# A change to a kernel

A Trainium2 kernel in Tile. Each change is traced through the code before it is run; then its result is given, and at the end why.

## The inputs

From the reference program:

~~~python
kernel_name = 'mk_hybrid_d1_jaxref_r4_f88e99'
~~~

The reference program's inputs, by name, type and shape:

~~~text
L0_attn_a_x: float32 [8, 1024, 256]
L0_attn_a_ln_w: float32 [256]
L0_attn_a_ln_b: float32 [256]
L0_attn_a_Wq: float32 [256, 256]
L0_attn_a_Wk: float32 [256, 256]
L0_attn_a_Wv: float32 [256, 512]
L0_attn_a_Wg: float32 [256, 512]
L0_attn_a_g_norm_w: float32 [128]
L0_attn_a_Wo: float32 [512, 256]
L0_attn_b_wq: float32 [256, 256]
L0_attn_b_bq: float32 [256]
L0_attn_b_wk: float32 [256, 256]
L0_attn_b_bk: float32 [256]
L0_attn_b_wv: float32 [256, 256]
L0_attn_b_bv: float32 [256]
L0_attn_b_wo: float32 [256, 256]
L0_attn_b_bo: float32 [256]
L0_attn_b_rel_bias: float32 [32, 16]
L0_ffn_W_r: float32 [256, 256]
L0_ffn_W_k: float32 [256, 256]
L0_ffn_W_v: float32 [256, 256]
L0_ffn_mu_r: float32 [256]
L0_ffn_mu_k: float32 [256]
~~~

## The kernel

This version passes the check below. Parts that the changes do not touch are left out, as marked.

~~~python
from contextlib import ExitStack
import numpy as np
import concourse.bass as bass
import concourse.tile as tile
from concourse import mybir
from concourse._compat import with_exitstack
F32 = mybir.dt.float32
BF16 = mybir.dt.bfloat16
AF = mybir.ActivationFunctionType
ALU = mybir.AluOpType
AX = mybir.AxisListType
PSUM = bass.MemoryType.PSUM
DRAM = bass.MemoryType.DRAM
P = 128
B, T, D = 8, 1024, 256
NT = T // P
ND = D // P
HALF = 512
EPS = 1e-5
RH, RDK, RDV = 4, 64, 128
AH, AHD = 16, 16
NG = 4
NPAIR = AH // 2
NBUCK, MAXDIST = 32, 128
Q_PARTS, K_PARTS = (0, 0, 1, 1, 0, 2), (0, 1, 0, 1, 2, 0)
N_STEP = NT - 2
NC, CT = 4, 2 * P
VW = AHD + 1
LEAD = 3
BESIDE = 12.5
ROW_SHIFT = 6 * AHD
ROW_STEP = ROW_SHIFT + 2
ROWS = ROW_STEP + 3 * N_STEP
NSTAT = ROWS - ROW_SHIFT
NU = 3 * P - 1
_C = {}
# ... lines 37 to 42 left out
NCONST = _at
def constants():
    f = np.float32
    c = np.zeros((P, NCONST), f)
    def put(name, a):
        c[:, _C[name][0] : _C[name][1]] = a.reshape(P, -1)
# ... lines 49 to 67 left out
    stat = np.zeros((2, NSTAT, T), f)
# ... lines 69 to 71 left out
        for part in range(3):
# ... lines 73 to 75 left out
    far = np.zeros((NSTAT, 4), f)
    far[0:2, 3] = 1.0
    for s in range(N_STEP):
        for part in range(3):
# ... lines 80 to 85 left out
    bucket = np.maximum(np.where(n < half, n, np.minimum(large, NBUCK - 1)), 0)
    assert (bucket[n >= P] == NBUCK - 1).all()
    hot = np.zeros((NBUCK, NU), f)
    hot[bucket, np.arange(NU)] += 1.0
    hot[0] -= 1.0
    return {"c_main": c, "c_stat": stat, "c_far": far, "c_hot": hot}
def laid_out(inp):
    a = {k: np.asarray(v) for k, v in inp.items()}
    out = {"x": a["L0_attn_a_x"]}
    for k in ("Wq", "Wk", "Wv", "Wg", "Wo"):
        out["a_" + k] = a["L0_attn_a_" + k]
    chan = lambda v: v.reshape(ND, P).T
    out["a_ln"] = np.stack([chan(a["L0_attn_a_ln_w"]), chan(a["L0_attn_a_ln_b"])], axis=1)
    out["a_gn"] = a["L0_attn_a_g_norm_w"].reshape(P, 1)
    for k in ("W_r", "W_k", "W_v"):
        out["f_" + k] = a["L0_ffn_" + k].T
    out["f_mu"] = np.stack([chan(a["L0_ffn_mu_r"]), chan(a["L0_ffn_mu_k"])], axis=1)
    for k in ("wq", "wk", "wv", "wo"):
        out["b_" + k] = a["L0_attn_b_" + k].T
    out["b_bqk"] = np.stack([chan(a["L0_attn_b_bq"]), chan(a["L0_attn_b_bk"])], axis=1)
    out["b_bv"] = chan(a["L0_attn_b_bv"])
    out["b_bo"] = a["L0_attn_b_bo"].reshape(1, D)
    out["b_rel"] = a["L0_attn_b_rel_bias"]
    out.update(constants())
    return {k: np.ascontiguousarray(v) for k, v in out.items()}
@with_exitstack
def layer_kernel(ctx: ExitStack, tc: tile.TileContext, ap: dict, out: bass.AP):
# ... lines 113 to 120 left out
    cpool = ctx.enter_context(tc.tile_pool(name="const", bufs=1))
    psum = ctx.enter_context(tc.tile_pool(name="psum", bufs=2, space=PSUM))
    dram = ctx.enter_context(tc.tile_pool(name="dram", bufs=1, space=DRAM))
    def const(shape, name, dt=F32):
        return cpool.tile(shape, dt, tag=name, name=name)
    def bank(tag, name, bufs):
        return psum.tile([P, HALF], F32, tag=tag, name=name, bufs=bufs)
    def misc(name):
        return bank("m", name, 2)
    def mm(o, lhsT, rhs, start=True, stop=True):
        nc.tensor.matmul(o, lhsT, rhs, start=start, stop=stop)
    cm = const([P, NCONST], "cm")
    nc.scalar.dma_start(cm, ap["c_main"])
    def part(name):
        return cm[:, _C[name][0] : _C[name][1]]
    ident, mask = part("ident"), part("mask")
# ... lines 137 to 148 left out
    wo_a = const([P, RH, D], "wo_a")
    nc.scalar.dma_start(wo_a, ap["a_Wo"].rearrange("(h p) n -> p h n", p=P))
    gn = const([P, 1], "gn")
    nc.scalar.dma_start(gn, ap["a_gn"])
    nc.vector.tensor_scalar(wo_a, wo_a, gn, 0.5, ALU.mult, ALU.mult)
    mu = const([P, 2, ND], "mu")
    nc.sync.dma_start(mu, ap["f_mu"])
    wf = {}
    for k in ("W_r", "W_k", "W_v"):
        wf[k] = const([P, ND, D], k)
        nc.sync.dma_start(wf[k], ap["f_" + k].rearrange("(c p) n -> p c n", p=P))
    nc.vector.tensor_scalar(wf["W_v"], wf["W_v"], 0.5, None, ALU.mult)
    wb = {}
    for k in ("wq", "wk", "wv", "wo"):
        wb[k] = const([P, ND, D], "b" + k)
        nc.sync.dma_start(wb[k], ap["b_" + k].rearrange("(c p) n -> p c n", p=P))
    bqk = const([P, 2, ND], "bqk")
    nc.sync.dma_start(bqk, ap["b_bqk"])
    nc.vector.tensor_scalar(wb["wq"], wb["wq"], AHD**-0.5, None, ALU.mult)
    nc.vector.tensor_scalar(bqk[:, 0, :], bqk[:, 0, :], AHD**-0.5, None, ALU.mult)
    gcb = const([P, RH // 2, RDV], "gcb")
    nc.vector.memset(gcb, 1.0)
    for pr in range(RH // 2):
        nc.vector.tensor_scalar(gcb[:, pr, :], gcb[:, pr, :], gc[:, pr : pr + 1], None, ALU.mult)
    qblks = [const([P, RH // 2, 2, P], f"qblk{i}") for i in range(2)]
# ... lines 174 to 181 left out
    for t in vst:
        nc.gpsimd.memset(t[:, :, :, AHD:VW], 1.0)
    acc = psum.tile([P, HALF], F32, tag="acc", name="acc", bufs=1)
    nc.vector.memset(acc, 0.0)
    stk = [
        [dram.tile([AH, ROWS, T], BF16, name=f"stk{i}{s}", tag=f"stk{i}{s}") for s in range(2)]
        for i in range(2)
    ]
    vd = [dram.tile([NG, NT, P, 4 * VW], F32, name=f"vd{i}", tag=f"vd{i}") for i in range(2)]
    xd = [dram.tile([T, D], F32, name=f"xd{i}", tag=f"xd{i}") for i in range(3)]
    ud = dram.tile([AH, NU], F32, name="ud", tag="ud")
    bo = const([P, D], "bo")
    with tc.tile_pool(name="setup", bufs=1) as sp:
        rel = sp.tile([NBUCK, AH], F32, name="rel")
        nc.gpsimd.dma_start(rel, ap["b_rel"])
        hot = sp.tile([NBUCK, NU], F32, name="hot")
        nc.gpsimd.dma_start(hot, ap["c_hot"])
        ups = misc("ups")
        mm(ups[:AH, :NU], rel, hot)
        usb = sp.tile([AH, NU], F32, name="usb")
        nc.vector.tensor_copy(usb, ups[:AH, :NU])
        nc.gpsimd.dma_start(ud, usb)
        bv, bo1 = sp.tile([P, ND], F32, name="bv"), sp.tile([1, D], F32, name="bo1")
        nc.gpsimd.dma_start(bv, ap["b_bv"])
        nc.gpsimd.dma_start(bo1, ap["b_bo"])
        bps = misc("bps")
        for c in range(ND):
            mm(bps[0:1, :D], bv[:, c : c + 1], wb["wo"][:, c], c == 0, c == ND - 1)
        nc.vector.tensor_tensor(bo1, bo1, bps[0:1, :D], ALU.add)
        bod = dram.tile([1, D], F32, name="bod")
        nc.gpsimd.dma_start(bod, bo1)
        nc.gpsimd.dma_start(
            bo, bass.AP(tensor=bod.tensor, offset=bod.offset, ap=[[0, P], [1, D]])
        )
        stat = sp.tile([NSTAT, 2, T], F32, name="stat")
        nc.sync.dma_start(stat, ap["c_stat"].rearrange("s r t -> r s t"))
        far = sp.tile([NSTAT, 4], F32, name="far")
        nc.sync.dma_start(far, ap["c_far"])
        d31 = sp.tile([NSTAT, AH], F32, name="d31")
        d0 = sp.tile([NSTAT, AH], F32, name="d0")
        nc.gpsimd.dma_start(d31, ap["b_rel"][NBUCK - 1].partition_broadcast(NSTAT))
        nc.gpsimd.dma_start(d0, ap["b_rel"][0].partition_broadcast(NSTAT))
        nc.vector.tensor_tensor(d31, d31, d0, ALU.subtract)
        fac = sp.tile([NSTAT, AH], F32, name="fac")
        nc.vector.tensor_scalar(fac, d31, 0.0, far[:, 3:4], ALU.mult, ALU.add)
        for part in range(3):
            db = sp.tile([NSTAT, AH], BF16, name=f"db{part}")
            nc.vector.tensor_copy(db, d31)
            nc.vector.tensor_tensor(d31, d31, db, ALU.subtract)
            nc.vector.scalar_tensor_tensor(fac, db, far[:, part : part + 1], fac, ALU.mult, ALU.add)
        qr = sp.tile([NSTAT, T], BF16, name="qr")
        nc.vector.tensor_copy(qr, stat[:, 0])
        for h in range(AH):
            kr = sp.tile([NSTAT, T], BF16, name="kr", tag="kr", bufs=2)
            nc.vector.tensor_scalar(kr, stat[:, 1], fac[:, h : h + 1], None, ALU.mult)
            for i in range(2):
                nc.sync.dma_start(stk[i][0][h, ROW_SHIFT:, :], qr)
                nc.sync.dma_start(stk[i][1][h, ROW_SHIFT:, :], kr)
    work = ctx.enter_context(tc.tile_pool(name="work", bufs=2))
    def small(shape, name, bufs=2, dt=F32):
        return work.tile(shape, dt, tag=name, name=name, bufs=bufs)
    def tile2k(tag, bufs=1):
        return work.tile([P, HALF], F32, tag=tag, name=tag, bufs=bufs)
    def rstd(a, var, n, scale, eps, name):
        nc.gpsimd.tensor_scalar(a, var, scale, eps, ALU.mult, ALU.add)
        y = small([P, n], name + "_y")
        nc.gpsimd.tensor_tensor(y, a, mhalf[:, :n], ALU.pow)
        t = small([P, n], name + "_t", 1)
        nc.gpsimd.tensor_tensor(t, y, y, ALU.mult)
        nc.gpsimd.tensor_tensor(t, t, a, ALU.mult)
        nc.gpsimd.tensor_scalar(t, t, -0.5, 1.5, ALU.mult, ALU.add)
        nc.gpsimd.tensor_tensor(y, y, t, ALU.mult)
        return y
    def stats(xc, name):
        st = small([P, 2, 6], name + "_st", 1)
        mv = small([P, 2, 2], name + "_mv")
        for n in range(2):
            nc.vector.bn_stats(st[:, n, :], xc[:, n, :])
            nc.vector.bn_aggr(mv[:, n, :], st[:, n, :])
        a = small([P, 2], name + "_a", 1)
        return mv, rstd(a, mv[:, :, 1], 2, 1.0, EPS, name)
    def turned(src, ps):
        p4 = ps.rearrange("p (c n t) -> p c n t", c=ND, n=2)
        for i in range(2):
            for c in range(ND):
                nc.tensor.transpose(p4[:, c, i, :], src[:, i, c * P : (c + 1) * P], ident)
        return ps.rearrange("p (c t) -> p c t", c=ND)
    def normed(xc, mv, rs):
        z = small([P, 2, D], "z", 2)
        for n in range(2):
            nc.vector.tensor_scalar(
                z[:, n], xc[:, n], mv[:, n, 0:1], rs[:, n : n + 1], ALU.subtract, ALU.mult
            )
        return z
    def rows_in(ap2, c):
        return ap2[c * CT : (c + 1) * CT, :].rearrange("(n p) d -> p n d", p=P)
    xc = {}
    def retention(b):
        def rbank(name):
            return bank("r", name, 1)
        norms = {}
        def prepare(c):
            t = work.tile([P, 2, D], F32, tag="xc", name="xc", bufs=4)
            nc.sync.dma_start(t, rows_in(x[b], c))
            xc[b, c] = t
            mv, rs1 = stats(t, "a")
            v2, a2 = small([P, 2], "a_v2"), small([P, 2], "a_a2")
            nc.gpsimd.tensor_tensor(v2, mv[:, :, 1], rs1, ALU.mult)
            nc.gpsimd.tensor_tensor(v2, v2, rs1, ALU.mult)
            rs2 = rstd(a2, v2, 2, 1.0, EPS, "a2")
            rz = small([P, 2], "a_rz")
            nc.gpsimd.tensor_tensor(rz, rs1, rs2, ALU.mult)
            s1, m1 = small([P, 2], "a_s1"), small([P, 2], "a_m1")
            nc.gpsimd.tensor_scalar(s1, rs1, 1.0, 1.0, ALU.mult, ALU.add)
            nc.gpsimd.tensor_tensor(m1, mv[:, :, 0], rs1, ALU.mult)
            norms[c] = mv, rz, s1, m1
        def turn(c):
            mv, rz, s1, m1 = norms.pop(c)
            t = xc[b, c]
            z = normed(t, mv, rz)
            for n in range(2):
                nc.vector.tensor_scalar(
                    t[:, n], t[:, n], s1[:, n : n + 1], m1[:, n : n + 1], ALU.mult, ALU.subtract
                )
            ps = turned(z, rbank("ntp"))
            nT = work.tile([P, ND, CT], F32, tag="nT", name="nT", bufs=1)
            for c in range(ND):
                nc.scalar.activation(
                    nT[:, c], ps[:, c], AF.Identity,
                    scale=ln[:, 0, c : c + 1], bias=ln[:, 1, c : c + 1],
                )
            return nT
        nTs, tas, vss, gss = {}, {}, {}, {}
        def project(n, w, name):
            ps = rbank(name)
            for c in range(ND):
                mm(ps, nTs[n // 2][:, c, (n % 2) * P : (n % 2 + 1) * P], w[:, c],
                   c == 0, c == ND - 1)
            return ps
        def queries_keys(n):
            qps = project(n, wqk.rearrange("p c s n -> p c (s n)"), "qps")
            q4 = qps.rearrange("p (h s d) -> p h s d", s=2, d=32)
            ta, tb = tile2k("ta", 2), tile2k("tb")
            nc.vector.tensor_tensor(
                ta.rearrange("p (g d) -> p g d", d=32), qps.rearrange("p (g d) -> p g d", d=32),
                cos[:, n, :].unsqueeze(1).to_broadcast([P, 16, 32]), ALU.mult,
            )
            sn = sin[:, n, :].unsqueeze(1).to_broadcast([P, 8, 32])
            a4 = ta.rearrange("p (h s d) -> p h s d", s=2, d=32)
            b4 = tb.rearrange("p (h s d) -> p h s d", s=2, d=32)
            for s in range(2):
                nc.vector.tensor_tensor(b4[:, :, s, :], q4[:, :, 1 - s, :], sn, ALU.mult)
            for s, op in ((0, ALU.subtract), (1, ALU.add)):
                nc.gpsimd.tensor_tensor(a4[:, :, s, :], a4[:, :, s, :], b4[:, :, s, :], op)
            ah = ta.rearrange("p (h d) -> p h d", d=RDK)
            nc.gpsimd.tensor_tensor(
                ah, ah, dec.unsqueeze(2).to_broadcast([P, 2 * RH, RDK]), ALU.mult
            )
            tas[n] = ta
        def values(n):
            vps = project(n, wv_a, "vps")
            vss[n] = tile2k("vs", 2)
            nc.scalar.copy(vss[n], vps)
        def gates(n):
            gps = project(n, wg_a, "gps")
            gs, eg = tile2k("gs", 2), tile2k("eg")
            nc.scalar.activation(eg, gps, AF.Tanh, scale=0.5)
            nc.vector.scalar_tensor_tensor(gs, eg, 1.0, gps, ALU.add, ALU.mult)
            gss[n] = gs
        S = None
        prepare(0)
        yield 0.1
        nTs[0] = turn(0)
        yield 1
        queries_keys(0)
        yield 8
# ... lines 358 to 361 left out
        yield 8
        for n in range(NT):
            more = n + 1 < NT
            ta, vs, gs = tas.pop(n), vss.pop(n), gss.pop(n)
            tps = rbank("tps").rearrange("p (k t) -> p k t", k=4)
            for k in range(4):
                nc.tensor.transpose(tps[:, k, :], ta[:, k * P : (k + 1) * P], ident)
            qb = qblks[n % 2]
            for hh in range(2):
                r = slice(hh * RDK, (hh + 1) * RDK)
                nc.scalar.copy(qb[r, :, hh, :], tps[r, 0:2, :])
            kT = small([P, 2, P], "kT")
            nc.scalar.copy(kT, tps[:, 2:4, :])
            yield 2
            if more:
                if n % 2 == 1:
                    nTs[n // 2 + 1] = turn(n // 2 + 1)
                    yield 2
                queries_keys(n + 1)
                yield 8
            aps = rbank("aps")
            for pr in range(2):
                mm(aps[:, pr * 256 : (pr + 1) * 256], kT[:, pr, :],
                   qb[:, pr].rearrange("p h t -> p (h t)"))
            at = tile2k("at")
            nc.vector.tensor_tensor(
                at.rearrange("p (h t) -> p h t", h=RH), aps.rearrange("p (h t) -> p h t", h=RH),
                mask.unsqueeze(1).to_broadcast([P, RH, P]), ALU.mult,
            )
            yield 4
            if more:
                values(n + 1)
                yield 8
            ops = rbank("ops")
            for h in range(RH):
                o = ops[:, h * RDV : (h + 1) * RDV]
                mm(o, at[:, h * P : (h + 1) * P], vs[:, h * RDV : (h + 1) * RDV], True, S is None)
                if S is not None:
                    mm(o, qb[:, h // 2, h % 2, :], S[:, h // 2, :], False, True)
# ... lines 401 to 409 left out
            g3 = gs.rearrange("p (h v) -> p h v", h=RH)
            nc.gpsimd.tensor_tensor(g3, g3, rr.unsqueeze(2).to_broadcast([P, RH, RDV]), ALU.mult)
            yield 8
            if more:
                sps = rbank("sps").rearrange("p (r h v) -> p r h v", r=2, h=2)
                for pr in range(2):
                    mm(sps[:, pr].rearrange("p h v -> p (h v)"),
                       ta[:, 256 + pr * P : 256 + (pr + 1) * P], vs[:, pr * 256 : (pr + 1) * 256])
                S2 = small([P, RH // 2, RDV], "S", 3)
                for hh in range(2):
                    r = slice(hh * RDK, (hh + 1) * RDK)
                    if S is None:
                        nc.vector.tensor_tensor(S2[r], gcb[r], sps[r, :, hh, :], ALU.mult)
                    else:
# ... lines 424 to 426 left out
                S = S2
                yield 4
                gates(n + 1)
                if n % 2 == 0 and n // 2 + 2 < NC:
                    prepare(n // 2 + 2)
                yield 8
            gtp = rbank("gtp")
            for h in range(RH):
                nc.tensor.transpose(
                    gtp[:, h * P : (h + 1) * P], gs[:, h * RDV : (h + 1) * RDV], ident
                )
            gT = tile2k("gT")
            nc.scalar.copy(gT, gtp)
            yield 2
            wps = rbank("wps")
            for h in range(RH):
                mm(wps[:, :D], gT[:, h * P : (h + 1) * P], wo_a[:, h, :], h == 0, h == RH - 1)
            xn = xc[b, n // 2][:, n % 2, :]
            nc.vector.tensor_tensor(xn, xn, wps[:, :D], ALU.add)
            if n % 2 == 1:
                done.add(("r", b, n // 2))
            yield 8
    def ffn_chunk(xt, carry, name):
        mv, rs = stats(xt, name)
        yield 0.1
        ps = turned(normed(xt, mv, rs), misc("ftp"))
        zT = work.tile([P, ND, CT + 1], F32, tag="zT", name="zT", bufs=2)
        if carry[0] is None:
            nc.gpsimd.memset(zT[:, :, 0:1], 0.0)
        else:
            nc.gpsimd.tensor_copy(zT[:, :, 0:1], carry[0])
        nc.scalar.copy(zT[:, :, 1 : CT + 1], ps)
        carry[0] = small([P, ND, 1], name + "_last")
        nc.gpsimd.tensor_copy(carry[0], zT[:, :, CT : CT + 1])
        prev, cur = zT[:, :, 0:CT], zT[:, :, 1 : CT + 1]
        xk = work.tile([P, ND, CT], F32, tag="xk", name="xk", bufs=2)
        xr = work.tile([P, ND, CT], F32, tag="xr", name="xr", bufs=2)
        nc.gpsimd.tensor_tensor(xk, cur, prev, ALU.subtract)
        for c in range(ND):
            nc.vector.scalar_tensor_tensor(
                xr[:, c], xk[:, c], mu[:, 0, c : c + 1], prev[:, c], ALU.mult, ALU.add
            )
            nc.scalar.activation(xk[:, c], xk[:, c], AF.Copy, scale=mu[:, 1, c : c + 1])
        nc.gpsimd.tensor_tensor(xk, xk, prev, ALU.add)
        yield 2
        kps = misc("kps").rearrange("p (d t) -> p d t", d=ND)
        for d in range(ND):
            for c in range(ND):
                mm(kps[:, d], wf["W_k"][:, c, d * P : (d + 1) * P], xk[:, c], c == 0, c == ND - 1)
        ka = work.tile([P, ND, CT], F32, tag="ka", name="ka", bufs=2)
        nc.scalar.activation(ka, kps, AF.Relu)
        nc.gpsimd.tensor_tensor(ka, ka, ka, ALU.mult)
        yield 8
        def to_tokens(src, w, name):
            ps = misc(name)
            for i in range(2):
                for c in range(ND):
                    mm(ps[:, i * D : (i + 1) * D], src[:, c, i * P : (i + 1) * P], w[:, c],
                       c == 0, c == ND - 1)
            return ps
        rps = to_tokens(xr, wf["W_r"], "rps")
        er = tile2k("er", 2)
        nc.scalar.activation(er, rps, AF.Tanh, scale=0.5)
        yield 8
        yps = to_tokens(ka, wf["W_v"], "yps")
        nc.vector.scalar_tensor_tensor(er, er, 1.0, yps, ALU.add, ALU.mult)
        xf = xt.rearrange("p n d -> p (n d)")
        nc.gpsimd.tensor_tensor(xf, xf, er, ALU.add)
        yield 8
    def ffn_front(b):
        carry = [None]
        for c in range(NC):
            while ("r", b, c) not in done:
                yield 0
            yield from ffn_chunk(xc[b, c], carry, "f")
            nc.sync.dma_start(rows_in(xd[b % 3], c), xc[b, c])
            done.add(("f", b, c))
    def rows_of(s, b, blk, t0, p):
        d = stk[b % 2][s]
        return bass.AP(
            tensor=d.tensor, offset=d.offset + (8 * blk * ROWS + AHD * p) * T + t0,
            ap=[[ROWS * T, 8], [T, AHD], [1, CT]],
        )
    def project_b(b):
        while b >= 2 and (("w", b - 2) not in done or ("p", b - 2) not in done):
            yield 0
        for ch in range(NC):
            while ("f", b, ch) not in done:
                yield 0
            mv, rs = stats(xc[b, ch], "b")
            yield 0.1
            ps = turned(normed(xc.pop((b, ch)), mv, rs), misc("btp"))
            hT = work.tile([P, ND, CT], F32, tag="hT", name="hT", bufs=1)
            nc.scalar.copy(hT, ps)
            yield 2
            for s, w in ((0, "wq"), (1, "wk")):
# ... lines 523 to 527 left out
                pt = [
                    work.tile([P, 2, CT], BF16, tag=f"qk{i}", name=f"qk{i}", bufs=2)
                    for i in range(3)
                ]
                res = work.tile([P, 2, CT], F32, tag="res", name="res", bufs=1)
# ... lines 533 to 564 left out
    def load_head(b, h):
        q = work.tile([ROWS, T], BF16, tag="q", name="q", bufs=10)
        k = work.tile([ROWS, T], BF16, tag="k", name="k", bufs=10)
        for s, t in ((0, q), (1, k)):
            nc.sync.dma_start(t, stk[b % 2][s][h])
        stacks[b, h] = (q, k)
    def near_bias(j, tag, bufs):
        t = work.tile([P, 2, 2 * P], F32, tag=tag, name=tag, bufs=bufs)
        nc.sync.dma_start(
            t, bass.AP(tensor=ud.tensor, offset=ud.offset + 2 * j * NU,
                       ap=[[1, P], [NU, 2], [1, 2 * P]]),
        )
        return t
    def maxima(b, j):
        pm = pms[j % 2]
        hank = near_bias(j, "hk1", 2)
        junk = work.tile([P, 2 * P], BF16, tag="jmax", name="jmax", bufs=1)
        for qr in range(NT):
# ... lines 583 to 616 left out
        ps = bank("p1", "mxp", 2)
# ... lines 618 to 621 left out
        md = dram.tile([2, NT, 2, P], BF16, name="md", tag="md", bufs=3)
# ... lines 623 to 631 left out
    def weigh(b, g):
        if g == 0:
            ons[b] = work.tile([P, NT, D], F32, tag="on", name="on", bufs=1)
        on = ons[b]
        va = work.tile([P, NT, 4 * VW], F32, tag="va", name="va", bufs=2)
        nc.sync.dma_start(va, vd[b % 2][g].rearrange("n p w -> p n w"))
        hank = [near_bias(2 * g + i, "hk2", 3) for i in range(2)]
        for hf in range(2):
            def values(kt, es):
                for j, e in enumerate(es):
                    mm(acc[32 * j : 32 * j + VW, :], va[:, kt, j * VW : (j + 1) * VW], e,
                       kt == 0, kt == NT - 1)
            last = None
            for kt in range(NT):
                es = []
                near = [qr for qr in (NT - 2 - kt, NT - 1 - kt) if qr >= 0 and qr // 4 == hf]
                for jj in range(4):
# ... lines 649 to 658 left out
                    e = work.tile([P, HALF], F32, tag="e", name="e", bufs=6)
# ... lines 660 to 667 left out
            nc.scalar.copy(o, acc)
            tp = bank("s2", "otp", 2)
            t4 = tp.rearrange("p (n h d) -> p n h d", n=4, d=32)
            for i in range(4):
                nc.tensor.transpose(tp[:, i * P : (i + 1) * P], o[:, i * P : (i + 1) * P], ident)
            ri = small([P, 4, 4], "ri")
            nc.vector.reciprocal(ri, t4[:, :, :, AHD])
            nc.vector.tensor_tensor(
                on[:, 4 * hf : 4 * hf + 4, 64 * g : 64 * g + 64].rearrange(
# ... lines 677 to 683 left out
    def output_b(b):
        while ("w", b) not in done:
            yield 0
        on = ons[b]
        carry = [None]
        for c in range(NC):
            xt = work.tile([P, 2, D], F32, tag="xo", name="xo", bufs=2)
            nc.sync.dma_start(xt, rows_in(xd[b % 3], c))
            nc.gpsimd.tensor_tensor(xt, xt, bo.unsqueeze(1).to_broadcast([P, 2, D]), ALU.add)
            qr = NT - 2 - 2 * c
            ps = turned(on[:, qr : qr + 2, :], misc("obt"))
            oT = work.tile([P, ND, CT], F32, tag="oT", name="oT", bufs=1)
            nc.scalar.copy(oT[:, :, ::-1], ps)
            yield 2
            bps = misc("bop")
            for i in range(2):
                for k in range(ND):
                    mm(bps[:, i * D : (i + 1) * D], oT[:, k, i * P : (i + 1) * P], wb["wo"][:, k],
                       k == 0, k == ND - 1)
            xf = xt.rearrange("p n d -> p (n d)")
            nc.vector.tensor_tensor(xf, xf, bps, ALU.add)
            yield 8
            yield from ffn_chunk(xt, carry, "g")
            nc.sync.dma_start(rows_in(out[b], c), xt)
        done.add(("o", b))
    done = set()
    def lane(make):
        for b in range(B):
            yield from make(b)
    def ahead(b):
        while b >= 3 and ("o", b - 3) not in done:
            yield 0
        yield from retention(b)
    lanes = [lane(output_b), lane(project_b), lane(ffn_front), lane(ahead)]
    def beside(credit, until=None):
        idle = 0
        while lanes and (until not in done if until else credit > 0.0):
            g = lanes.pop(0)
            cost = next(g, None)
            if cost is None:
                continue
            lanes.append(g)
            credit -= cost
            idle = 0 if cost else idle + 1
            if idle > len(lanes):
                assert until is None
                break
        return min(credit, 0.0)
    def all_maxima():
        for b in range(B):
            for j in range(NPAIR):
                if j == 0:
                    beside(0.0, ("j", b))
                for h in (2 * j, 2 * j + 1):
                    load_head(b, h)
                yield from maxima(b, j)
            done.add(("p", b))
    def all_weighed():
        for b in range(B):
            for g in range(NG):
                yield from weigh(b, g)
# ... lines 745 to 752 left out
def kernel(**inputs):
# ... lines 754 to 757 left out
    aps = {
        k[3:]: nc.dram_tensor(k, v.shape, mybir.dt.from_np(v.dtype), kind="ExternalInput").ap()
        for k, v in arrays.items()
    }
    out = nc.dram_tensor("out_0", (B, T, D), F32, kind="ExternalOutput").ap()
# ... lines 763 to 767 left out
~~~

## The check

Each version is built for the chip and then run in the instruction-level simulator with its race detector on. The run must end, and the outputs must be finite and agree with the reference within bounds. A version can fail by a data race, a semaphore race, a deadlock, NaN or inf, wrong values, a read of memory that it has not written, or a refusal by the build. The simulator fills memory that was never written with NaN and refuses most reads of bytes that still belong to an earlier tile. Tile gives a tile its slot at its first write; tiles of one tag take their slots in the order in which the code first writes them, while other ready work may be reordered; a deadlock over slots is found when the kernel is built. The race detector takes semaphore waits and drains, with what follows from them, as order. Queue order serves between TensorE's matmuls and transposes, except in the row-tile case below; on another engine it does not order a compute instruction's write after an earlier compute instruction's read, whatever the distance. It also counts as data races, when nothing orders them, two engines on one PSUM bank and 32-partition quadrant, reads included; two matmuls from different row tiles of one tiling mode into one bank and quadrant; and two Pool instructions in which different Q7 cores both read or both write the same 16 partitions, the cores being counted from each operand's start partition. A wait on an engine's compute instruction covers its earlier compute instructions. Most reads of SBUF or PSUM bytes last written under another tensor's name are refused, padding included.

## Change 1, to the kernel above

~~~diff
--- before.py
+++ after.py
@@ -1,4 +1,5 @@
 from contextlib import ExitStack
+import ml_dtypes
 import numpy as np
 import concourse.bass as bass
 import concourse.tile as tile
@@ -27,7 +28,7 @@
 NC, CT = 4, 2 * P
 VW = AHD + 1
 LEAD = 3
-BESIDE = 12.5
+BESIDE = 9.0
 ROW_SHIFT = 6 * AHD
 ROW_STEP = ROW_SHIFT + 2
 ROWS = ROW_STEP + 3 * N_STEP
@@ -88,7 +89,7 @@
     hot = np.zeros((NBUCK, NU), f)
     hot[bucket, np.arange(NU)] += 1.0
     hot[0] -= 1.0
-    return {"c_main": c, "c_stat": stat, "c_far": far, "c_hot": hot}
+    return {"c_main": c, "c_stat": stat.astype(ml_dtypes.bfloat16), "c_far": far, "c_hot": hot}
 def laid_out(inp):
     a = {k: np.asarray(v) for k, v in inp.items()}
     out = {"x": a["L0_attn_a_x"]}
@@ -126,9 +127,20 @@
     def bank(tag, name, bufs):
         return psum.tile([P, HALF], F32, tag=tag, name=name, bufs=bufs)
     def misc(name):
-        return bank("m", name, 2)
+        return bank("m", name, 3)
+    order = mybir.DependencyInfo(mybir.DependencyClass.NoSync, mybir.DependencyReason.DATA)
+    queue = {"lane": None}
+    def on_pe(ins):
+        lane = queue["lane"]
+        if lane is not None:
+            if queue.get(lane) is not None:
+                tc.add_manual_dep(ins.ins if hasattr(ins, "ins") else ins, queue[lane], order, reason="lane")
+            queue[lane] = (ins.ins if hasattr(ins, "ins") else ins).name
+        return ins
     def mm(o, lhsT, rhs, start=True, stop=True):
-        nc.tensor.matmul(o, lhsT, rhs, start=start, stop=stop)
+        on_pe(nc.tensor.matmul(o, lhsT, rhs, start=start, stop=stop))
+    def turn(o, i):
+        on_pe(nc.tensor.transpose(o, i, ident))
     cm = const([P, NCONST], "cm")
     nc.scalar.dma_start(cm, ap["c_main"])
     def part(name):
@@ -151,21 +163,6 @@
     gn = const([P, 1], "gn")
     nc.scalar.dma_start(gn, ap["a_gn"])
     nc.vector.tensor_scalar(wo_a, wo_a, gn, 0.5, ALU.mult, ALU.mult)
-    mu = const([P, 2, ND], "mu")
-    nc.sync.dma_start(mu, ap["f_mu"])
-    wf = {}
-    for k in ("W_r", "W_k", "W_v"):
-        wf[k] = const([P, ND, D], k)
-        nc.sync.dma_start(wf[k], ap["f_" + k].rearrange("(c p) n -> p c n", p=P))
-    nc.vector.tensor_scalar(wf["W_v"], wf["W_v"], 0.5, None, ALU.mult)
-    wb = {}
-    for k in ("wq", "wk", "wv", "wo"):
-        wb[k] = const([P, ND, D], "b" + k)
-        nc.sync.dma_start(wb[k], ap["b_" + k].rearrange("(c p) n -> p c n", p=P))
-    bqk = const([P, 2, ND], "bqk")
-    nc.sync.dma_start(bqk, ap["b_bqk"])
-    nc.vector.tensor_scalar(wb["wq"], wb["wq"], AHD**-0.5, None, ALU.mult)
-    nc.vector.tensor_scalar(bqk[:, 0, :], bqk[:, 0, :], AHD**-0.5, None, ALU.mult)
     gcb = const([P, RH // 2, RDV], "gcb")
     nc.vector.memset(gcb, 1.0)
     for pr in range(RH // 2):
@@ -183,68 +180,87 @@
         nc.gpsimd.memset(t[:, :, :, AHD:VW], 1.0)
     acc = psum.tile([P, HALF], F32, tag="acc", name="acc", bufs=1)
     nc.vector.memset(acc, 0.0)
-    stk = [
-        [dram.tile([AH, ROWS, T], BF16, name=f"stk{i}{s}", tag=f"stk{i}{s}") for s in range(2)]
-        for i in range(2)
-    ]
+    stk = [dram.tile([2, AH, ROWS, T], BF16, name=f"stk{i}", tag=f"stk{i}") for i in range(2)]
     vd = [dram.tile([NG, NT, P, 4 * VW], F32, name=f"vd{i}", tag=f"vd{i}") for i in range(2)]
     xd = [dram.tile([T, D], F32, name=f"xd{i}", tag=f"xd{i}") for i in range(3)]
     ud = dram.tile([AH, NU], F32, name="ud", tag="ud")
+    work = ctx.enter_context(tc.tile_pool(name="work", bufs=2))
+    def small(shape, name, bufs=2, dt=F32):
+        return work.tile(shape, dt, tag=name, name=name, bufs=bufs)
+    def tile2k(tag, bufs=1):
+        return work.tile([P, HALF], F32, tag=tag, name=tag, bufs=bufs)
+    mu = const([P, 2, ND], "mu")
+    wf = {k: const([P, ND, D], k) for k in ("W_r", "W_k", "W_v")}
+    wb = {k: const([P, ND, D], "b" + k) for k in ("wq", "wk", "wv", "wo")}
+    bqk = const([P, 2, ND], "bqk")
     bo = const([P, D], "bo")
-    with tc.tile_pool(name="setup", bufs=1) as sp:
-        rel = sp.tile([NBUCK, AH], F32, name="rel")
-        nc.gpsimd.dma_start(rel, ap["b_rel"])
-        hot = sp.tile([NBUCK, NU], F32, name="hot")
-        nc.gpsimd.dma_start(hot, ap["c_hot"])
+    def later():
+        nc.sync.dma_start(mu, ap["f_mu"])
+        for k, t in wf.items():
+            nc.sync.dma_start(t, ap["f_" + k].rearrange("(c p) n -> p c n", p=P))
+        nc.vector.tensor_scalar(wf["W_v"], wf["W_v"], 0.5, None, ALU.mult)
+        for k, t in wb.items():
+            nc.sync.dma_start(t, ap["b_" + k].rearrange("(c p) n -> p c n", p=P))
+        nc.sync.dma_start(bqk, ap["b_bqk"])
+        nc.vector.tensor_scalar(wb["wq"], wb["wq"], AHD**-0.5, None, ALU.mult)
+        nc.vector.tensor_scalar(bqk[:, 0, :], bqk[:, 0, :], AHD**-0.5, None, ALU.mult)
+        yield 0.1
+        rel = small([NBUCK, AH], "rel", 1)
+        nc.sync.dma_start(rel, ap["b_rel"])
+        hot = tile2k("e", 6)
+        nc.sync.dma_start(hot[:NBUCK, :NU], ap["c_hot"])
         ups = misc("ups")
-        mm(ups[:AH, :NU], rel, hot)
-        usb = sp.tile([AH, NU], F32, name="usb")
-        nc.vector.tensor_copy(usb, ups[:AH, :NU])
-        nc.gpsimd.dma_start(ud, usb)
-        bv, bo1 = sp.tile([P, ND], F32, name="bv"), sp.tile([1, D], F32, name="bo1")
-        nc.gpsimd.dma_start(bv, ap["b_bv"])
-        nc.gpsimd.dma_start(bo1, ap["b_bo"])
+        mm(ups[:AH, :NU], rel, hot[:NBUCK, :NU])
+        usb = tile2k("e", 6)
+        nc.vector.tensor_copy(usb[:AH, :NU], ups[:AH, :NU])
+        nc.sync.dma_start(ud, usb[:AH, :NU])
+        yield 2
+        bv, bo1 = small([P, ND], "bv", 1), small([1, D], "bo1", 1)
+        nc.sync.dma_start(bv, ap["b_bv"])
+        nc.sync.dma_start(bo1, ap["b_bo"])
         bps = misc("bps")
         for c in range(ND):
             mm(bps[0:1, :D], bv[:, c : c + 1], wb["wo"][:, c], c == 0, c == ND - 1)
         nc.vector.tensor_tensor(bo1, bo1, bps[0:1, :D], ALU.add)
         bod = dram.tile([1, D], F32, name="bod")
-        nc.gpsimd.dma_start(bod, bo1)
-        nc.gpsimd.dma_start(
+        nc.sync.dma_start(bod, bo1)
+        nc.sync.dma_start(
             bo, bass.AP(tensor=bod.tensor, offset=bod.offset, ap=[[0, P], [1, D]])
         )
-        stat = sp.tile([NSTAT, 2, T], F32, name="stat")
-        nc.sync.dma_start(stat, ap["c_stat"].rearrange("s r t -> r s t"))
-        far = sp.tile([NSTAT, 4], F32, name="far")
+        yield 4
+        c_stat = ap["c_stat"]
+        nc.sync.dma_start(
+            stk[0][:, :, ROW_SHIFT:, :].rearrange("i h r t -> (i h) r t"),
+            bass.AP(tensor=c_stat.tensor, offset=c_stat.offset,
+                    ap=[[0, 2 * AH], [T, NSTAT], [1, T]]),
+        )
+        stat = work.tile([ROWS, T], BF16, tag="k", name="stat", bufs=10)
+        nc.sync.dma_start(stat[:NSTAT], c_stat[1])
+        far = small([NSTAT, 4], "far", 1)
         nc.sync.dma_start(far, ap["c_far"])
-        d31 = sp.tile([NSTAT, AH], F32, name="d31")
-        d0 = sp.tile([NSTAT, AH], F32, name="d0")
-        nc.gpsimd.dma_start(d31, ap["b_rel"][NBUCK - 1].partition_broadcast(NSTAT))
-        nc.gpsimd.dma_start(d0, ap["b_rel"][0].partition_broadcast(NSTAT))
+        d31, d0 = small([NSTAT, AH], "d31", 1), small([NSTAT, AH], "d0", 1)
+        nc.sync.dma_start(d31, ap["b_rel"][NBUCK - 1].partition_broadcast(NSTAT))
+        nc.sync.dma_start(d0, ap["b_rel"][0].partition_broadcast(NSTAT))
         nc.vector.tensor_tensor(d31, d31, d0, ALU.subtract)
-        fac = sp.tile([NSTAT, AH], F32, name="fac")
+        fac = small([NSTAT, AH], "fac", 1)
         nc.vector.tensor_scalar(fac, d31, 0.0, far[:, 3:4], ALU.mult, ALU.add)
         for part in range(3):
-            db = sp.tile([NSTAT, AH], BF16, name=f"db{part}")
+            db = small([NSTAT, AH], f"db{part}", 1, BF16)
             nc.vector.tensor_copy(db, d31)
             nc.vector.tensor_tensor(d31, d31, db, ALU.subtract)
             nc.vector.scalar_tensor_tensor(fac, db, far[:, part : part + 1], fac, ALU.mult, ALU.add)
-        qr = sp.tile([NSTAT, T], BF16, name="qr")
-        nc.vector.tensor_copy(qr, stat[:, 0])
         for h in range(AH):
-            kr = sp.tile([NSTAT, T], BF16, name="kr", tag="kr", bufs=2)
-            nc.vector.tensor_scalar(kr, stat[:, 1], fac[:, h : h + 1], None, ALU.mult)
-            for i in range(2):
-                nc.sync.dma_start(stk[i][0][h, ROW_SHIFT:, :], qr)
-                nc.sync.dma_start(stk[i][1][h, ROW_SHIFT:, :], kr)
-    work = ctx.enter_context(tc.tile_pool(name="work", bufs=2))
-    def small(shape, name, bufs=2, dt=F32):
-        return work.tile(shape, dt, tag=name, name=name, bufs=bufs)
-    def tile2k(tag, bufs=1):
-        return work.tile([P, HALF], F32, tag=tag, name=tag, bufs=bufs)
+            kr = work.tile([ROWS, T], BF16, tag="k", name="kr", bufs=10)[:NSTAT]
+            nc.vector.tensor_scalar(kr, stat[:NSTAT], fac[:, h : h + 1], None, ALU.mult)
+            nc.sync.dma_start(
+                stk[1][:, h, ROW_SHIFT:, :].rearrange("i r t -> r i t"),
+                kr.unsqueeze(1).to_broadcast([NSTAT, 2, T]),
+            )
+            if h % 4 == 3:
+                yield 0.1
     def rstd(a, var, n, scale, eps, name):
         nc.gpsimd.tensor_scalar(a, var, scale, eps, ALU.mult, ALU.add)
-        y = small([P, n], name + "_y")
+        y = small([P, n], name + "_y", 4)
         nc.gpsimd.tensor_tensor(y, a, mhalf[:, :n], ALU.pow)
         t = small([P, n], name + "_t", 1)
         nc.gpsimd.tensor_tensor(t, y, y, ALU.mult)
@@ -254,7 +270,7 @@
         return y
     def stats(xc, name):
         st = small([P, 2, 6], name + "_st", 1)
-        mv = small([P, 2, 2], name + "_mv")
+        mv = small([P, 2, 2], name + "_mv", 4)
         for n in range(2):
             nc.vector.bn_stats(st[:, n, :], xc[:, n, :])
             nc.vector.bn_aggr(mv[:, n, :], st[:, n, :])
@@ -264,7 +280,7 @@
         p4 = ps.rearrange("p (c n t) -> p c n t", c=ND, n=2)
         for i in range(2):
             for c in range(ND):
-                nc.tensor.transpose(p4[:, c, i, :], src[:, i, c * P : (c + 1) * P], ident)
+                turn(p4[:, c, i, :], src[:, i, c * P : (c + 1) * P])
         return ps.rearrange("p (c t) -> p c t", c=ND)
     def normed(xc, mv, rs):
         z = small([P, 2, D], "z", 2)
@@ -277,25 +293,28 @@
         return ap2[c * CT : (c + 1) * CT, :].rearrange("(n p) d -> p n d", p=P)
     xc = {}
     def retention(b):
-        def rbank(name):
-            return bank("r", name, 1)
+        beside_first = b == 1
+        def room(tag, bufs=1):
+            if beside_first:
+                tag, bufs = ("q", 10) if tag in ("ta", "vs", "gs") else ("k", 10)
+            return tile2k(tag, bufs)
         norms = {}
         def prepare(c):
-            t = work.tile([P, 2, D], F32, tag="xc", name="xc", bufs=4)
+            t = work.tile([P, 2, D], F32, tag="xc", name="xc", bufs=5)
             nc.sync.dma_start(t, rows_in(x[b], c))
             xc[b, c] = t
             mv, rs1 = stats(t, "a")
-            v2, a2 = small([P, 2], "a_v2"), small([P, 2], "a_a2")
+            v2, a2 = small([P, 2], "a_v2", 4), small([P, 2], "a_a2", 4)
             nc.gpsimd.tensor_tensor(v2, mv[:, :, 1], rs1, ALU.mult)
             nc.gpsimd.tensor_tensor(v2, v2, rs1, ALU.mult)
             rs2 = rstd(a2, v2, 2, 1.0, EPS, "a2")
-            rz = small([P, 2], "a_rz")
+            rz = small([P, 2], "a_rz", 4)
             nc.gpsimd.tensor_tensor(rz, rs1, rs2, ALU.mult)
-            s1, m1 = small([P, 2], "a_s1"), small([P, 2], "a_m1")
+            s1, m1 = small([P, 2], "a_s1", 4), small([P, 2], "a_m1", 4)
             nc.gpsimd.tensor_scalar(s1, rs1, 1.0, 1.0, ALU.mult, ALU.add)
             nc.gpsimd.tensor_tensor(m1, mv[:, :, 0], rs1, ALU.mult)
             norms[c] = mv, rz, s1, m1
-        def turn(c):
+        def turn_chunk(c):
             mv, rz, s1, m1 = norms.pop(c)
             t = xc[b, c]
             z = normed(t, mv, rz)
@@ -303,8 +322,8 @@
                 nc.vector.tensor_scalar(
                     t[:, n], t[:, n], s1[:, n : n + 1], m1[:, n : n + 1], ALU.mult, ALU.subtract
                 )
-            ps = turned(z, rbank("ntp"))
-            nT = work.tile([P, ND, CT], F32, tag="nT", name="nT", bufs=1)
+            ps = turned(z, misc("ntp"))
+            nT = room("nT").rearrange("p (c t) -> p c t", c=ND)
             for c in range(ND):
                 nc.scalar.activation(
                     nT[:, c], ps[:, c], AF.Identity,
@@ -313,7 +332,7 @@
             return nT
         nTs, tas, vss, gss = {}, {}, {}, {}
         def project(n, w, name):
-            ps = rbank(name)
+            ps = misc(name)
             for c in range(ND):
                 mm(ps, nTs[n // 2][:, c, (n % 2) * P : (n % 2 + 1) * P], w[:, c],
                    c == 0, c == ND - 1)
@@ -321,7 +340,7 @@
         def queries_keys(n):
             qps = project(n, wqk.rearrange("p c s n -> p c (s n)"), "qps")
             q4 = qps.rearrange("p (h s d) -> p h s d", s=2, d=32)
-            ta, tb = tile2k("ta", 2), tile2k("tb")
+            ta, tb = room("ta", 2), room("tb")
             nc.vector.tensor_tensor(
                 ta.rearrange("p (g d) -> p g d", d=32), qps.rearrange("p (g d) -> p g d", d=32),
                 cos[:, n, :].unsqueeze(1).to_broadcast([P, 16, 32]), ALU.mult,
@@ -340,18 +359,34 @@
             tas[n] = ta
         def values(n):
             vps = project(n, wv_a, "vps")
-            vss[n] = tile2k("vs", 2)
+            vss[n] = room("vs", 2)
             nc.scalar.copy(vss[n], vps)
         def gates(n):
             gps = project(n, wg_a, "gps")
-            gs, eg = tile2k("gs", 2), tile2k("eg")
+            gs, eg = room("gs", 2), room("eg")
             nc.scalar.activation(eg, gps, AF.Tanh, scale=0.5)
             nc.vector.scalar_tensor_tensor(gs, eg, 1.0, gps, ALU.add, ALU.mult)
             gss[n] = gs
+        def turn_gated(n):
+            gtp = misc("gtp")
+            gs = gss.pop(n)
+            for h in range(RH):
+                turn(gtp[:, h * P : (h + 1) * P], gs[:, h * RDV : (h + 1) * RDV])
+            gT = room("gT")
+            nc.scalar.copy(gT, gtp)
+            return gT
+        def output(n, gT):
+            wps = misc("wps")
+            for h in range(RH):
+                mm(wps[:, :D], gT[:, h * P : (h + 1) * P], wo_a[:, h, :], h == 0, h == RH - 1)
+            xn = xc[b, n // 2][:, n % 2, :]
+            nc.vector.tensor_tensor(xn, xn, wps[:, :D], ALU.add)
+            if n % 2 == 1:
+                done.add(("r", b, n // 2))
         S = None
         prepare(0)
         yield 0.1
-        nTs[0] = turn(0)
+        nTs[0] = turn_chunk(0)
         yield 1
         queries_keys(0)
         yield 8
@@ -362,28 +397,34 @@
         yield 8
         for n in range(NT):
             more = n + 1 < NT
-            ta, vs, gs = tas.pop(n), vss.pop(n), gss.pop(n)
-            tps = rbank("tps").rearrange("p (k t) -> p k t", k=4)
+            ta, vs, gs = tas.pop(n), vss.pop(n), gss[n]
+            tps = misc("tps").rearrange("p (k t) -> p k t", k=4)
             for k in range(4):
-                nc.tensor.transpose(tps[:, k, :], ta[:, k * P : (k + 1) * P], ident)
-            qb = qblks[n % 2]
+                turn(tps[:, k, :], ta[:, k * P : (k + 1) * P])
+            qb = qblks[n % 2 if b > 1 else b]
             for hh in range(2):
                 r = slice(hh * RDK, (hh + 1) * RDK)
                 nc.scalar.copy(qb[r, :, hh, :], tps[r, 0:2, :])
-            kT = small([P, 2, P], "kT")
+            kT = small([P, 2, P], "kT", 3)
             nc.scalar.copy(kT, tps[:, 2:4, :])
             yield 2
+            if n > 0:
+                gT = turn_gated(n - 1)
+                yield 2
             if more:
                 if n % 2 == 1:
-                    nTs[n // 2 + 1] = turn(n // 2 + 1)
+                    nTs[n // 2 + 1] = turn_chunk(n // 2 + 1)
                     yield 2
                 queries_keys(n + 1)
                 yield 8
-            aps = rbank("aps")
+            if n > 0:
+                output(n - 1, gT)
+                yield 8
+            aps = misc("aps")
             for pr in range(2):
                 mm(aps[:, pr * 256 : (pr + 1) * 256], kT[:, pr, :],
                    qb[:, pr].rearrange("p h t -> p (h t)"))
-            at = tile2k("at")
+            at = room("at")
             nc.vector.tensor_tensor(
                 at.rearrange("p (h t) -> p h t", h=RH), aps.rearrange("p (h t) -> p h t", h=RH),
                 mask.unsqueeze(1).to_broadcast([P, RH, P]), ALU.mult,
@@ -392,7 +433,7 @@
             if more:
                 values(n + 1)
                 yield 8
-            ops = rbank("ops")
+            ops = misc("ops")
             for h in range(RH):
                 o = ops[:, h * RDV : (h + 1) * RDV]
                 mm(o, at[:, h * P : (h + 1) * P], vs[:, h * RDV : (h + 1) * RDV], True, S is None)
@@ -411,11 +452,11 @@
             nc.gpsimd.tensor_tensor(g3, g3, rr.unsqueeze(2).to_broadcast([P, RH, RDV]), ALU.mult)
             yield 8
             if more:
-                sps = rbank("sps").rearrange("p (r h v) -> p r h v", r=2, h=2)
+                sps = misc("sps").rearrange("p (r h v) -> p r h v", r=2, h=2)
                 for pr in range(2):
                     mm(sps[:, pr].rearrange("p h v -> p (h v)"),
                        ta[:, 256 + pr * P : 256 + (pr + 1) * P], vs[:, pr * 256 : (pr + 1) * 256])
-                S2 = small([P, RH // 2, RDV], "S", 3)
+                S2 = small([P, RH // 2, RDV], "S", 4)
                 for hh in range(2):
                     r = slice(hh * RDK, (hh + 1) * RDK)
                     if S is None:
@@ -430,22 +471,10 @@
                 if n % 2 == 0 and n // 2 + 2 < NC:
                     prepare(n // 2 + 2)
                 yield 8
-            gtp = rbank("gtp")
-            for h in range(RH):
-                nc.tensor.transpose(
-                    gtp[:, h * P : (h + 1) * P], gs[:, h * RDV : (h + 1) * RDV], ident
-                )
-            gT = tile2k("gT")
-            nc.scalar.copy(gT, gtp)
-            yield 2
-            wps = rbank("wps")
-            for h in range(RH):
-                mm(wps[:, :D], gT[:, h * P : (h + 1) * P], wo_a[:, h, :], h == 0, h == RH - 1)
-            xn = xc[b, n // 2][:, n % 2, :]
-            nc.vector.tensor_tensor(xn, xn, wps[:, :D], ALU.add)
-            if n % 2 == 1:
-                done.add(("r", b, n // 2))
-            yield 8
+        gT = turn_gated(NT - 1)
+        yield 2
+        output(NT - 1, gT)
+        yield 8
     def ffn_chunk(xt, carry, name):
         mv, rs = stats(xt, name)
         yield 0.1
@@ -456,8 +485,6 @@
         else:
             nc.gpsimd.tensor_copy(zT[:, :, 0:1], carry[0])
         nc.scalar.copy(zT[:, :, 1 : CT + 1], ps)
-        carry[0] = small([P, ND, 1], name + "_last")
-        nc.gpsimd.tensor_copy(carry[0], zT[:, :, CT : CT + 1])
         prev, cur = zT[:, :, 0:CT], zT[:, :, 1 : CT + 1]
         xk = work.tile([P, ND, CT], F32, tag="xk", name="xk", bufs=2)
         xr = work.tile([P, ND, CT], F32, tag="xr", name="xr", bufs=2)
@@ -468,6 +495,8 @@
             )
             nc.scalar.activation(xk[:, c], xk[:, c], AF.Copy, scale=mu[:, 1, c : c + 1])
         nc.gpsimd.tensor_tensor(xk, xk, prev, ALU.add)
+        carry[0] = small([P, ND, 1], name + "_last")
+        nc.gpsimd.tensor_copy(carry[0], zT[:, :, CT : CT + 1])
         yield 2
         kps = misc("kps").rearrange("p (d t) -> p d t", d=ND)
         for d in range(ND):
@@ -499,10 +528,9 @@
             while ("r", b, c) not in done:
                 yield 0
             yield from ffn_chunk(xc[b, c], carry, "f")
-            nc.sync.dma_start(rows_in(xd[b % 3], c), xc[b, c])
             done.add(("f", b, c))
     def rows_of(s, b, blk, t0, p):
-        d = stk[b % 2][s]
+        d = stk[s][b % 2]
         return bass.AP(
             tensor=d.tensor, offset=d.offset + (8 * blk * ROWS + AHD * p) * T + t0,
             ap=[[ROWS * T, 8], [T, AHD], [1, CT]],
@@ -515,7 +543,10 @@
                 yield 0
             mv, rs = stats(xc[b, ch], "b")
             yield 0.1
-            ps = turned(normed(xc.pop((b, ch)), mv, rs), misc("btp"))
+            xt = xc.pop((b, ch))
+            ps = turned(normed(xt, mv, rs), misc("btp"))
+            nc.gpsimd.tensor_tensor(xt, xt, bo.unsqueeze(1).to_broadcast([P, 2, D]), ALU.add)
+            nc.sync.dma_start(rows_in(xd[b % 3], ch), xt)
             hT = work.tile([P, ND, CT], F32, tag="hT", name="hT", bufs=1)
             nc.scalar.copy(hT, ps)
             yield 2
@@ -566,7 +597,7 @@
         q = work.tile([ROWS, T], BF16, tag="q", name="q", bufs=10)
         k = work.tile([ROWS, T], BF16, tag="k", name="k", bufs=10)
         for s, t in ((0, q), (1, k)):
-            nc.sync.dma_start(t, stk[b % 2][s][h])
+            nc.sync.dma_start(t, stk[s][b % 2, h])
         stacks[b, h] = (q, k)
     def near_bias(j, tag, bufs):
         t = work.tile([P, 2, 2 * P], F32, tag=tag, name=tag, bufs=bufs)
@@ -669,7 +700,7 @@
             tp = bank("s2", "otp", 2)
             t4 = tp.rearrange("p (n h d) -> p n h d", n=4, d=32)
             for i in range(4):
-                nc.tensor.transpose(tp[:, i * P : (i + 1) * P], o[:, i * P : (i + 1) * P], ident)
+                turn(tp[:, i * P : (i + 1) * P], o[:, i * P : (i + 1) * P])
             ri = small([P, 4, 4], "ri")
             nc.vector.reciprocal(ri, t4[:, :, :, AHD])
             nc.vector.tensor_tensor(
@@ -685,11 +716,9 @@
         while ("w", b) not in done:
             yield 0
         on = ons[b]
-        carry = [None]
         for c in range(NC):
-            xt = work.tile([P, 2, D], F32, tag="xo", name="xo", bufs=2)
+            xt = work.tile([P, 2, D], F32, tag="xo", name="xo", bufs=3)
             nc.sync.dma_start(xt, rows_in(xd[b % 3], c))
-            nc.gpsimd.tensor_tensor(xt, xt, bo.unsqueeze(1).to_broadcast([P, 2, D]), ALU.add)
             qr = NT - 2 - 2 * c
             ps = turned(on[:, qr : qr + 2, :], misc("obt"))
             oT = work.tile([P, ND, CT], F32, tag="oT", name="oT", bufs=1)
@@ -702,7 +731,15 @@
                        k == 0, k == ND - 1)
             xf = xt.rearrange("p n d -> p (n d)")
             nc.vector.tensor_tensor(xf, xf, bps, ALU.add)
+            xo[b, c] = xt
             yield 8
+    xo = {}
+    def ffn_back(b):
+        carry = [None]
+        for c in range(NC):
+            while (b, c) not in xo:
+                yield 0
+            xt = xo.pop((b, c))
             yield from ffn_chunk(xt, carry, "g")
             nc.sync.dma_start(rows_in(out[b], c), xt)
         done.add(("o", b))
@@ -711,18 +748,33 @@
         for b in range(B):
             yield from make(b)
     def ahead(b):
-        while b >= 3 and ("o", b - 3) not in done:
+        while b >= 2 and (("j", b - 2) not in done or (b >= 3 and ("o", b - 3) not in done)):
             yield 0
         yield from retention(b)
-    lanes = [lane(output_b), lane(project_b), lane(ffn_front), lane(ahead)]
+    def others():
+        yield from later()
+        yield from ahead(1)
+    def mostly():
+        for b in range(B):
+            if b != 1:
+                yield from ahead(b)
+    lanes = [
+        (i, make)
+        for i, make in enumerate(
+            (lane(ffn_back), lane(output_b), lane(project_b), lane(ffn_front), mostly(), others())
+        )
+    ]
     def beside(credit, until=None):
         idle = 0
         while lanes and (until not in done if until else credit > 0.0):
-            g = lanes.pop(0)
+            i, g = lanes.pop(0)
+            queue["lane"] = i
             cost = next(g, None)
+            queue["lane"] = None
             if cost is None:
+                idle = 0
                 continue
-            lanes.append(g)
+            lanes.append((i, g))
             credit -= cost
             idle = 0 if cost else idle + 1
             if idle > len(lanes):
~~~

### Trace

1. The diff in order.
   - Import, and `BESIDE` 12.5 to 9.0. `c_stat` becomes bf16.
   - PSUM: tag `m` 2 to 3, tag `r` dropped. `on_pe` adds same-lane TensorE edges; `turn` is new.
   - Setup moves to the generator `later()`. Its scratch uses tags `e` (6) and `k` (10) and small tags.
   - `stk` becomes one DRAM tile per side, `[2, AH, ROWS, T]`; `rows_of` and `load_head` are re-indexed.
   - Small tags `_y`, `_mv`, `a_v2`, `a_a2`, `a_rz`, `a_s1`, `a_m1` go to 4, `kT` to 3, `S` to 4. `xc` goes 4 to 5.
   - Retention: `room` sends batch 1's tiles to tags `q`/`k`; `turn_gated` and `output` run one iteration late; `qblks` index changes.
   - `ffn_chunk`: carry copy moved later. The `xd` store and `bo` add move to `project_b`. `output_b` is split from `ffn_back`; `xo` goes to 3.
   - Lanes: six, with `mostly()` and `others()` running batches 0 and 1 side by side.

2. PSUM. Before: m 2 + r 1 + acc 1 + p1 2 + s2 2 = 8 banks. After: 3 + 0 + 1 + 2 + 2 = 8. The Trainium skill gives 8 banks of 2 KiB. The known tags fit.

3. `stk`. Is every row the heads read written under the same name? `stk[0][:, :, ROW_SHIFT:, :]` takes `c_stat` plane 0 for 2·AH = 32 outer entries, NSTAT = 116 − 96 = 20 rows, 1024 columns, matching `[[0, 32],[T, 20],[1, T]]`. Key rows go to `stk[1][:, h, ROW_SHIFT:, :]` for both batch parities. `rows_of` takes `stk[s][b % 2]`, so its head stride ROWS·T still holds. The source is bf16 and so is the destination, so the SP queue does no cast, which the Trainium skill's DMA page allows only from GpSimd. Closed for the rows printed; `project_b` is partly left out.

4. `later()` against its users. It yields 0.1, 2, 4, then 0.1 after h = 3, 7, 11, 15: seven yields. `mu`, `wf` and `wb` are written in round 1, and `ffn_front` must first wait for `("r", 0, 0)`. `bo` is written in round 3. `hot[:NBUCK, :NU]` is 32 by 383 fp32 in a 512-wide tile, wholly written before `mm`. Closed.

5. Carry move. `carry[0]` now copies `zT[:, :, CT:]` after `xk` is built; nothing writes `zT` in between. The value is unchanged.

6. Tags `q`/`k` for batch 1. A [P, 512] fp32 row is 2048 bytes; [ROWS, 1024] bf16 is 2048 bytes too. Does batch 1 overlap `load_head(0, ·)`? Heads wait for `("j", 0)`. Batch 0 finishes `output(7)` in round R, `ffn_front` completes chunk 3 in R+6, and `project_b` starts it in R+7 and needs further rounds. Batch 1 trails by seven rounds and traces `output(7)` in R+7. No head tile is added before that on the printed yields, so this tag pair does not overflow here.

7. Now `xc`, 5 slots. Who holds them? `prepare` writes one tile per chunk. Its last access is in `project_b`: `nc.gpsimd.tensor_tensor(xt, xt, bo...)` and the store to `xd`. `lane(project_b)` and `lane(ffn_front)` take batches strictly in order, so no chunk of batch 1 reaches its release before `ffn_front(1)`, which starts after `("f", 0, 3)`.

8. First writes of tag `xc` in code order. `others()` enters `ahead(1)` in round 8, and its gate `b >= 2` is false. Batch 0's retention began in round 1, so the lag is 7 rounds, and both take one yield a round. Some lines of the prologue and of the loop are left out, but both batches run them, so the lag stays. `prepare(1)` must come before `turn_chunk(1)` at n = 1; `prepare(2)` is at n = 0, `prepare(3)` at n = 2. Batch 1 reaches its `prepare(2)` seven rounds after batch 0's, while batch 0's `prepare(3)` is two iterations later. So `(1,2)` is sixth, `(0,3)` seventh and `(1,3)` eighth. The first five are `(0,0) (0,1) (1,0) (1,1) (0,2)` in some order. The eighth needs three releases, which can only be `(0,0)`, `(0,1)` and `(0,2)`.

9. Is that met for the sixth and seventh? Count rounds in an even iteration from `output(n-1)` at round Y: aps Y+1, values Y+2, ops Y+3, sps Y+4, gates Y+5, next tps Y+6, `turn_gated` Y+7, `turn_chunk` Y+8. `ffn_front` takes Y+1 to Y+6; `project_b` does stats at Y+7 and `btp` with the release at Y+8, earlier in the round than `mostly`. So for `(0,3)`, the release of `(0,1)` is traced just before `turn_chunk(3)` of batch 0. For `(1,2)`, the release of `(0,0)` comes seven rounds before its own turn. Both are satisfiable on these counts.

10. The eighth, `(1,3)`. Let batch 0 trace `turn_chunk(3)` (n = 5) at round X. Batch 1 traces its own at X+7, with `ps = turned(z, misc("ntp"))`. Batch 0 goes on: queries X+1, `output(4)` X+2, aps X+3, values X+4, ops X+5, sps X+6, gates X+7, tps of n = 6 X+8, `turn_gated(5)` X+9, queries X+10, `output(5)` X+11. Only there is `("r", 0, 2)` added. `btp` of chunk `(0,2)` then comes at X+19. Any unseen yield in the loop moves X+11 and X+19 later, never the lag.

11. Can the scheduler run around it? `ntp` of `(1,3)` is a tag `m` tile first written at X+7 in code order. Its first write is a transpose of `z`, made by `normed(t, mv, rs)` from `xc (1,3)`. That load has no slot: the five hold `(1,0) (1,1) (1,2) (0,2) (0,3)`. A slot opens only with `(0,2)`, which needs `wps` of `output(5)`, `ftp`, `kps`, `rps` and `yps`, all `misc` tiles first written after X+7. Tiles of tag `m` get slots in code order, so these wait behind `ntp (1,3)`. Reordering other ready work does not help, and the three `m` slots do not help either, since order alone blocks.

12. Correction check on step 10: could `(1,3)` be delayed in tracing by any gate? `ahead(1)` has none, and `retention` has no wait on `xc` occupancy; `if n % 2 == 0 and n // 2 + 2 < NC: prepare(...)` runs unconditionally. `beside` pops and appends lanes, so even short credit calls keep one step per lane per round. The cycle stands.

13. Remaining places. Norm tiles: each batch holds at most two pending chunks, 4 in total, equal to the four slots. `qblks[b]` for b = 0 and 1 keeps the two concurrent batches apart. The `on_pe` edges run forward within a lane, so by themselves they close no cycle. `xd[b % 3]` is reused only after `("o", b-3)`, which `ahead` waits for.

14. Weighing. The slot cycle `xc (1,3)` → release of `(0,2)` → `m` tiles behind `ntp (1,3)` → `xc (1,3)` follows from printed yields and does not depend on timing. It would be met while slots are assigned at build time, before any value is computed. No other fault was found. The forecast is a deadlock over slots; the remaining doubt is in the round counts next to unprinted lines.

Verdict before the run: it deadlocks (chance of passing: 13 in 100).

### Result

The version deadlocked.

~~~text
DeadlockException: Deadlock detected!
Tile hk1_2869 (needed by I-2870, InstDMACopy from kernel.py::604) is waiting for a slot of tag 'hk1' (without tag= or offset=, a tile's tag is its name) of pool 'work' (bufs=2); all of that tag's slots are held by hk1_2597, hk1_2733.
Tile hk2_4135 (needed by I-4136, InstDMACopy from kernel.py::604) is waiting for a slot of tag 'hk2' (without tag= or offset=, a tile's tag is its name) of pool 'work' (bufs=3); all of that tag's slots are held by hk2_3000, hk2_3002, hk2_4133.
Tile xc_1233 (needed by I-1234, InstDMACopy from kernel.py::304) is waiting for a slot of tag 'xc' (without tag= or offset=, a tile's tag is its name) of pool 'work' (bufs=5); all of that tag's slots are held by xc_356, xc_460, xc_502, xc_658, xc_979.
If the tiles on a line above must be live at the same time, raise bufs= for their tag or give some of them another tag.
  line 815, in kernel: with tile.TileContext(nc, schedule_with_timeline_sim=True) as tc:
~~~

## Trying a fix

Steps 10 and 11 found this. The third line's xc_1233 is the eighth tile, (1,3); its holders xc_356, xc_460, xc_502, xc_658 and xc_979 fit (1,0), (0,2), (1,1), (1,2), (0,3). The hk1 and hk2 lines likely follow. One more slot makes (0,1) the needed release.

~~~diff
--- before.py
+++ after.py
@@ -301,5 +301,5 @@
         norms = {}
         def prepare(c):
-            t = work.tile([P, 2, D], F32, tag="xc", name="xc", bufs=5)
+            t = work.tile([P, 2, D], F32, tag="xc", name="xc", bufs=6)
             nc.sync.dma_start(t, rows_in(x[b], c))
             xc[b, c] = t
~~~

With six slots the eighth tile needs only two releases. By step 9, (0,1) is released just before batch 0 traces turn_chunk(3), seven rounds before batch 1 does, so no needed m tile stands behind ntp of (1,3). The slot costs 2048 more bytes a partition; constants, ten q and ten k slots and left-out tiles may leave little SBUF. A fault hidden behind the deadlock is the other risk. Chance of passing: 62 in 100.

The patched version was refused by the build.

~~~text
ValueError: Not enough space for pool "work" with 165.625 kb per partition, max_allocated=0 in MemoryType.SB. There was 163.875 kb per partition left
  Pool allocated at kernel.py:187
  line 816, in kernel: layer_kernel(tc, aps, out)
~~~

### A second try, on top of the first

The run shows the first try's patch falling short: the build refuses it for space before any slot is assigned, so its cause is untested. Pool "work" asks for 165.625 kb per partition and 163.875 is left, 1.75 too much. The sixth xc slot added 2 kb, [P, 2, D] in fp32, so five slots needed 163.625. A repair has to keep six and free 1.75 kb elsewhere. For every batch but 1, room("tb") and room("eg") each own a 2 kb slot, yet tb is written and last read inside queries_keys, eg inside gates, and one lane traces both in turn. One tag with bufs=1 serves both, provided no left-out line uses tag eg. Cutting xo, kT or S would shorten tiles that live across yields, and lanes could then wait on one another.

~~~diff
--- before.py
+++ after.py
@@ -364,5 +364,5 @@
         def gates(n):
             gps = project(n, wg_a, "gps")
-            gs, eg = room("gs", 2), room("eg")
+            gs, eg = room("gs", 2), room("tb")
             nc.scalar.activation(eg, gps, AF.Tanh, scale=0.5)
             nc.vector.scalar_tensor_tensor(gs, eg, 1.0, gps, ALU.add, ALU.mult)
~~~

Pool "work" falls to 163.625 kb, under 163.875 by 0.25. Each tb tile has its last reader in the code before the next is first written, in the same lane, so the shared slot closes no cycle; batch 1 uses tag k for both, as before. With six xc slots, (1,3) waits only for (0,1). What remains is a left-out use of eg, left-out yields in project_b, or a fault not yet reached. Chance of passing: 70 in 100.

The patched version passed the check.

The run confirms that six `xc` slots end the deadlock and that the pool fits once `eg` shares `tb`'s slot. It proves neither hunk alone and was not on a chip. The patch cures the fault. It gives up the overlap of `eg` with `tb` outside batch 1. The message prints only the `xc` wait of the cycle; the part through tag `m` is read from the code. The holders' identities rest on left-out lines. "A repair has to keep six" is too strong: a change to the lag or to the tags could also break the cycle, but a longer lag would upset step 6's count for `q` and `k`.

## Why change 1 failed

The rule is the check's: tiles of one tag are first written in code order, so a tile gets no slot before those ahead of it in its tag. Other ready work may be reordered, which does not break a cycle that runs through two tags. The kernel before the change ran retention in one lane, one batch after another, and wrote its retention PSUM tiles under tag `r`, apart from `m`. The second refusal is about space: the slots of a pool's tags must fit together in what is left of the partition.

On a chip. The build stops while the instructions are being ordered, so no program exists and nothing reaches a chip.

The trace in hindsight. The real cause was reached. Steps 7 to 11 decided it: in-order consumers, the lag of 7 rounds and (1,3) as eighth. The patched version bears it out: it leaves the lag and the `m` tags as they were, adds an `xc` slot, puts `eg` under `tb` for space, and passes. The result settles step 14's doubt about round counts near unprinted lines as far as the verdict goes. Steps 8 to 10 rest on left-out prologue and loop lines, and step 9 also on `project_b`, partly left out. Step 6's finding on `q`/`k` could not be tested by the failing run, which stopped in the build; the patched version, which keeps those tags, passed.

To carry over. When a change interleaves two streams of work on one pool tag, list the tag's first writes in code order, count the releases that each tile needs, and check whether any of those releases depends on a tile of another shared tag that is queued behind one which the waiting tile must feed. Before adding a slot, check that the pool still fits.
